# A change to a kernel

A Trainium2 kernel in raw Bass. Each change is traced through the code before it is run; then its result is given, and at the end why.

## The inputs

From the reference program:

~~~python
kernel_name = 'mk_xattn_ffn_d1_seqx_r4_040e11'
~~~

The reference program's inputs, by name, type and shape:

~~~text
x: float32 [128, 128, 256]
ctx_1024: float32 [128, 128, 256]
L0_xattn_Wq: float32 [256, 256]
L0_xattn_bq: float32 [256]
L0_xattn_Wk: float32 [256, 256]
L0_xattn_bk: float32 [256]
L0_xattn_Wv: float32 [256, 256]
L0_xattn_bv: float32 [256]
L0_xattn_Wo: float32 [256, 256]
L0_xattn_bo: float32 [256]
L0_ffn_router_w: float32 [32, 256]
L0_ffn_router_b: float32 [32]
L0_ffn_weights1: float32 [32, 256, 64]
L0_ffn_bias1: float32 [32, 64]
L0_ffn_weights2: float32 [32, 64, 256]
L0_ffn_bias2: float32 [32, 256]
~~~

## The kernel

This version passes the check below. Parts that the changes do not touch are left out, as marked.

~~~python
from contextlib import ExitStack
import numpy as np
import concourse.bass as bass
from concourse import mybir
F32 = mybir.dt.float32
F32R = mybir.dt.float32r
BF16 = mybir.dt.bfloat16
I32 = mybir.dt.int32
U32 = mybir.dt.uint32
ALU = mybir.AluOpType
ACT = mybir.ActivationFunctionType
AX = mybir.AxisListType
P = 128
HD = 16
QB = 4
ROW = 260
COL_TOKEN, COL_EXPERT, COL_MEAN, COL_RSTD = 256, 257, 258, 259
NOWHERE = 1 << 30
EPS = 1e-5
RING = 20
GP = 4
W1R = 5
W1C = 192
LAG = 6
DEEP = 4
AT_ONCE = 4
FIRST_PAGES = 40
SCALE = HD ** -0.5
HI_LO = ((0, 0), (0, 1), (1, 0))
ROUND = 1.5 * 2.0 ** 30
C_IDENT, C_TRI, C_MASK, C_SEL, C_DOWN, C_TOKEN, C_ONE = 0, 128, 256, 258, 262, 294, 298
C_ALL = 299
def constants():
    c = np.zeros((P, C_ALL), np.float32)
    p = np.arange(P)
    c[:, C_IDENT:C_IDENT + P] = np.eye(P)
    c[:, C_TRI:C_TRI + P] = p[:, None] < p[None, :]
    c[:, C_MASK:C_MASK + 2] = p[:, None] // HD % 2 == np.arange(2)
    c[:, C_SEL:C_SEL + 4] = -1.0 * (p[:, None] % 32 == np.arange(4))
    c[:, C_DOWN:C_DOWN + 32] = 32 - np.arange(32)
    c[:, C_TOKEN:C_TOKEN + QB] = p[:, None] + P * np.arange(QB)
    c[64, C_ONE] = 1.0
    return c
def build(nc, x, ctxT, wq, wk, wv, wo, bq, bk, bv, bo, wr, rb, w1, w2, consts, out):
    NB = x.shape[0]
    D = x.shape[2]
    NQ = NB // QB
    E = wr.shape[2]
    HID = w2.shape[0] - 1
    TOKENS = NB * P
    PAGES = -(-(TOKENS // P + E) // RING) * RING
    x_q = x.rearrange("(q b) t d -> q t b d", b=QB)
    out_rows = out.rearrange("b t d -> (b t) d")
    pages = nc.dram_tensor("pages", (PAGES * P, ROW), F32).ap()
    page_view = pages.rearrange("(n p) c -> p n c", p=P)
    ctx = ExitStack()
    with ctx:
        def sb(name, shape, dt=F32):
            return ctx.enter_context(nc.sbuf_tensor(name, [P] + shape, dt))
        def ps(name):
            return ctx.enter_context(nc.psum_tensor(name, [P, 512], F32))
        def sem(name):
            return ctx.enter_context(nc.semaphore(name))
        cst = sb("cst", [C_ALL])
        wqkv = sb("wqkv", [3, 2, 2, D], F32R)
        wo_s = sb("wo_s", [2, D])
        wr_s = sb("wr_s", [2, E])
        bq_s, bk_s = sb("bq_s", [2]), sb("bk_s", [2])
# ... lines 69 to 77 left out
        xn, xn2 = sb("xn", [QB, D]), sb("xn2", [QB, D])
        xnT = sb("xnT", [2, 2, QB * P], F32R)
        xn2T = sb("xn2T", [2, QB * P])
        cT = sb("cT", [2, QB * P])
        cHi, cLo = sb("cHi", [2, 2, QB * P], F32R), sb("cLo", [2, 2, QB * P], F32R)
        qk = sb("qk", [6144])
        qM = qk[:, 0:4096].rearrange("p (a m c t) -> p a m c t", a=2, m=2, c=2)
        kT = qk[:, 4096:6144].rearrange("p (a c t) -> p a c t", a=2, c=2)
        qMh = qM.bitcast(BF16).rearrange("p a m c (t w) -> p a m c t w", w=2)[:, :, :, :, :, 1]
        kTh = kT.bitcast(BF16).rearrange("p a c (t w) -> p a c t w", w=2)[:, :, :, :, 1]
        arena = sb("arena", [8192])
        pt = arena[:, 0:4096].rearrange("p (a g i k) -> p a g i k", a=2, g=4, i=4)
        vs = arena[:, 4096:8192].rearrange("p (a u h d) -> p a u h d", a=2, u=QB, h=16)
        wraw = arena[:, 0:6 * D].rearrange("p (w i d) -> p w i d", w=3, i=2)
        mx, mxT = sb("mx", [P], BF16), sb("mxT", [P], BF16)
        tr, inv, nrm, aT = sb("tr", [512]), sb("inv", [16]), sb("nrm", [2 * P]), sb("aT", [2, P])
# ... lines 94 to 118 left out
        w1p = cT[:, :, :].rearrange("p c t -> p (c t)")[:, 0:W1R * W1C].rearrange("p (n c) -> p n c", c=W1C)
        sc = [ps(f"sc{g}") for g in range(4)]
        mb = [ps("m0"), ps("m1")]
        pA, pB = ps("pA"), ps("pB")
        m1h = mb[1][:, :].bitcast(BF16)
        names = """ld_c0 ld_c1 ld_cst ld_wk ld_wq ld_wv ld_b ld_wo ld_wr ld_w1 ld_w2 fill fill0 fill1 fill2 fill3
          pool_init dve_init cst_ready mask_ready wk_hi wq_hi wv_hi wk_lo wq_lo wv_lo w2_zero ex_init
          bvT_done bvT_out bo_done bo_out rbT_done rbp_out rb4_out
          S_done T_done PV_done O_done V_done proj_done mxT_done xnT_done xn2T_done lg_done lgT_done rk_done
          exp_out V_out proj_out xnT_out xn2T_out lgs_out rk_out xn_out xn2_out
          max_out mxT_out tr_out inv_out nrm_out aT_out x2_out sq_out stat1_out agg1_out xnTl_out
# ... lines 130 to 134 left out
          scattered table_in page_in0 page_in1 page_in2 page_in3 page_in4 wrote0 wrote1 wrote2 wrote3 wrote4
          w1_out pn_out pT_done h_done y_done pT_out h_out po_out""".split()
        names += [f"ld_x{k}_{u}" for k in range(4) for u in range(QB)]
        S = {n: sem(n) for n in names}
        def after(eng, name, per, q, k):
            eng.wait_ge(S[name], q * per + k + 1)
        block = ctx.enter_context(nc.Block())
        def live(q):
            return 0 <= q < NQ
        def back(s, u, n):
            d, v = divmod(u - n, QB)
            return s + d, v
        def chunk_of(s, u):
            return (s + 2, 0) if u == 3 else (s + 1, u + 1)
        @block.sync
        def _(sp):
            def load_x(q, u):
                sp.dma_start(xs[:, q % 4, u], x[q * QB + u]).then_inc(S[f"ld_x{q % 4}_{u}"], 16)
            def load_ctx(q, c):
                if q >= 1:
                    after(sp, "ctx_out", 1, q - 1, 0)
                sp.dma_start(cT[:, c], ctxT[q, :, c]).then_inc(S[f"ld_c{c}"], 16)
            for u in range(QB):
                load_x(0, u)
            sp.dma_start(cst[:, :], consts).then_inc(S["ld_cst"], 16)
            load_ctx(0, 0)
            load_ctx(0, 1)
            sp.dma_start(wraw[:, 1], wk).then_inc(S["ld_wk"], 16)
            sp.dma_start(wraw[:, 0], wq).then_inc(S["ld_wq"], 16)
            sp.dma_start(wraw[:, 2], wv).then_inc(S["ld_wv"], 16)
            for dst, src in ((bq_s[:, :], bq), (bk_s[:, :], bk), (bv_s[:, :], bv), (bo_s[:, :], bo), (rb_s[:, :], rb)):
                sp.dma_start(dst, src).then_inc(S["ld_b"], 16)
            sp.dma_start(wo_s[:, :, :], wo).then_inc(S["ld_wo"], 16)
            for u in range(QB):
                load_x(1, u)
            sp.dma_start(wr_s[:, :, :], wr).then_inc(S["ld_wr"], 16)
            load_ctx(1, 0)
            load_ctx(1, 1)
            for u in range(QB):
                load_x(2, u)
            load_ctx(2, 0)
            load_ctx(2, 1)
            for u in range(QB):
                load_x(3, u)
            sp.wait_ge(S["pool_init"], 6)
            sp.dma_start(page_view[:, 0:FIRST_PAGES, :],
                         empty[:, :].unsqueeze(1).to_broadcast([P, FIRST_PAGES, ROW])).then_inc(S["fill"], 16)
            load_ctx(3, 0)
            load_ctx(3, 1)
            for q in range(NQ):
                for u in range(QB):
                    after(sp, "x2_out", 4, q, u)
                    if live(q + 4):
                        load_x(q + 4, u)
                    n = FIRST_PAGES + 4 * q + u
                    if n < PAGES:
                        sp.dma_start(page_view[:, n, :], empty[:, :]).then_inc(S[f"fill{q % 4}"], 16)
                    if u == 3 and live(q + 4):
                        load_ctx(q + 4, 0)
                    if u == 0 and q >= 1 and live(q + 3):
                        load_ctx(q + 3, 1)
                if q == 1:
                    sp.dma_start(w2s[64:P, :, :], empty[64:P, 0:D].unsqueeze(1).to_broadcast([64, E, D])).then_inc(S["w2_zero"], 16)
                if q == 5:
                    sp.wait_ge(S["w2_zero"], 16)
                    sp.dma_start(w2s[0:HID + 1, :, :], w2).then_inc(S["ld_w2"], 16)
            after(sp, "T_done", 16, NQ - 1, 15)
            sp.dma_start(w1s, w1).then_inc(S["ld_w1"], 16)
            sp.wait_ge(S["scattered"], 64 * NQ)
            with nc.allow_non_contiguous_dma(reason="one word of each page"):
                sp.dma_start(table, pages.rearrange("(n p) c -> n p c", p=P)[:, 0, COL_EXPERT:COL_EXPERT + 1]
                             .rearrange("n c -> c n").bitcast(I32)).then_inc(S["table_in"], 16)
            for n in range(0, PAGES, GP):
                g = n % RING // GP
                if n >= RING:
                    sp.wait_ge(S[f"wrote{g}"], n // RING * (16 * GP))
                sp.dma_start(pr[:, g * GP:(g + 1) * GP, :], page_view[:, n:n + GP, :]).then_inc(S[f"page_in{g}"], 16)
            for g in range(RING // GP):
                sp.wait_ge(S[f"wrote{g}"], 16 * GP * (PAGES // RING))
        @block.gpsimd
        def _(pool):
# ... lines 216 to 227 left out
            def rstd1(q):
                r, m, g = rs1[:, q % 2, :], nm1[:, q % 2, :], ag1[:, q % 2]
                after(pool, "agg1_out", 4, q, 3)
                if q >= 2:
                    after(pool, "xn_out", 2, q - 2, 1)
                pool.tensor_scalar(r, g[:, :, 1], EPS, None, ALU.add).then_inc(S["var1_out"], 1)
                after(pool, "var1_out", 1, q, 0)
                pool.tensor_tensor(r, r, half[:, :], ALU.pow).then_inc(S["pow1_out"], 1)
                after(pool, "pow1_out", 1, q, 0)
                pool.tensor_tensor(m, g[:, :, 0], r, ALU.mult).then_inc(S["mr1_out"], 1)
                after(pool, "mr1_out", 1, q, 0)
                pool.tensor_scalar(m, m, -1.0, None, ALU.mult).then_inc(S["rstd1_out"], 1)
# ... lines 240 to 253 left out
            def add_bo(q):
                if q == 0:
                    pool.wait_ge(S["bo_out"], 1)
                after(pool, "xn_out", 2, q, 1)
                pool.tensor_tensor(xs[:, q % 4], xs[:, q % 4], bo_s[:, :].unsqueeze(1).to_broadcast([P, QB, D]),
                                   ALU.add).then_inc(S["xb_out"], 1)
            def split(q):
                for c in range(2):
                    pool.wait_ge(S[f"ld_c{c}"], q * 16 + 16)
                if q >= 2:
                    after(pool, "V_done", 4, q - 2, 3)
                pool.tensor_copy(cHi[:, q % 2], cT[:, :, :]).then_inc(S["ctx_hi"], 1)
                after(pool, "ctx_hi", 1, q, 0)
                pool.tensor_tensor(cLo[:, q % 2], cT[:, :, :], cHi[:, q % 2].bitcast(F32), ALU.subtract).then_inc(S["ctx_out"], 1)
            def meta(q):
                if q == 0:
                    pool.wait_ge(S["ld_cst"], 16)
                    pool.tensor_copy(tok[:, :], cst[:, C_TOKEN:C_TOKEN + QB]).then_inc(S["tok_out"], 1)
                after(pool, "idx_out", 1, q, 0)
                pool.tensor_scalar(expert[:, :], idx[:, :], -1.0, float(E), ALU.mult, ALU.add).then_inc(S["expert_out"], 1)
                after(pool, "tok_out", 1, q, 0)
                pool.tensor_copy(row[:, q % 4, :, COL_TOKEN].bitcast(I32), tok[:, :])
                after(pool, "expert_out", 1, q, 0)
                pool.tensor_copy(row[:, q % 4, :, COL_EXPERT].bitcast(I32), expert[:, :]).then_inc(S["meta_out"], 1)
                pool.tensor_scalar(tok[:, :], tok[:, :], float(QB * P), None, ALU.add).then_inc(S["tok_out"], 1)
            def each(t):
                return t[:, :].unsqueeze(1).to_broadcast([P, QB, E])
            def fresh_pages(q):
                after(pool, "rk_out", 1, q, 0)
# ... lines 283 to 324 left out
                after(pool, "slot_int", 1, q, 0)
                after(pool, "meta_out", 1, q, 0)
                for u in range(QB):
                    pool.indirect_dma_start(
                        pages, bass.IndirectOffsetOnAxis(slot_i[:, u:u + 1], 0), row[:, q % 4, u, :], None,
                        bounds_check=last_slot, oob_is_err=False).then_inc(S["scattered"], 16)
            rstd1(0)
            split(0)
            split(1)
            for s in range(-1, NQ + 3):
                if live(s - 1):
                    rstd2(s - 1, 0)
                if live(s - 3):
                    place(s - 3)
                if live(s + 2):
                    rstd1(s + 2)
                if s >= 0 and live(s + 2):
                    split(s + 2)
                if live(s - 1):
                    rstd2(s - 1, 1)
# ... lines 345 to 355 left out
                    out_rows, bass.IndirectOffsetOnAxis(pr[:, r, COL_TOKEN:COL_TOKEN + 1].bitcast(U32), 0),
                    pr[:, r, 0:D], None, bounds_check=last_token, oob_is_err=False).then_inc(S[f"wrote{r // GP}"], 16)
        @block.scalar
        def _(act):
            act.wait_ge(S["ld_wk"], 16)
            act.activation(wqkv[:, 1, 0], wraw[:, 1], ACT.Copy).then_inc(S["wk_hi"], 1)
            act.wait_ge(S["ld_wq"], 16)
            act.activation(wqkv[:, 0, 0], wraw[:, 0], ACT.Copy, scale=SCALE).then_inc(S["wq_hi"], 1)
            act.wait_ge(S["ld_wv"], 16)
            act.activation(wqkv[:, 2, 0], wraw[:, 2], ACT.Copy).then_inc(S["wv_hi"], 1)
            def norm1(q, u):
                after(act, "rstd1_out", 1, q, 0)
                ins = act.activation(xn[:, u, :], xs[:, q % 4, u, :], ACT.Identity,
                                     scale=rs1[:, q % 2, u:u + 1], bias=nm1[:, q % 2, u:u + 1])
                if u % 2:
                    ins.then_inc(S["xn_out"], 1)
            def norm2(q, u):
                after(act, "rstd2_out", 2, q, u // 2)
                if u == 0:
                    after(act, "sq_out", 4, q, 2)
                ins = act.activation(xn2[:, u, :], row[:, q % 4, u, 0:D], ACT.Identity,
                                     scale=row[:, q % 4, u, COL_RSTD:COL_RSTD + 1],
                                     bias=row[:, q % 4, u, COL_MEAN:COL_MEAN + 1])
                if u % 2:
                    ins.then_inc(S["xn2_out"], 1)
            def squares(q, u):
                after(act, "x2_out", 4, q, u)
                act.activation(xn2[:, 2 * (u // 3), :], row[:, q % 4, u, 0:D], ACT.Square, scale=D ** -0.5,
                               accum_out=row[:, q % 4, u, COL_RSTD:COL_RSTD + 1]).then_inc(S["sq_out"], 1)
            def xnT_copy(q, h):
                after(act, "xnT_done", 2, q, h)
                act.activation(xnT[:, 0, :, 2 * P * h:2 * P * (h + 1)], pA[:, :].rearrange("p (c t) -> p c t", c=2),
                               ACT.Copy).then_inc(S["xnT_out"], 1)
            def xn2T_copy(q, h):
                after(act, "xn2T_done", 2, q, h)
                act.activation(xn2T[:, :, 2 * P * h:2 * P * (h + 1)], pA[:, :].rearrange("p (c t) -> p c t", c=2),
                               ACT.Copy).then_inc(S["xn2T_out"], 1)
            def exps(q, u):
                for g in range(4):
                    after(act, "T_done", 16, q, 4 * u + g)
                    act.activation(pt[:, u % 2, g].rearrange("p i k -> p (i k)"), sc[g][:, :], ACT.Exp).then_inc(S["exp_out"], 1)
            def v_copy(q, u):
                after(act, "V_done", 4, q, u)
                act.activation(vs[:, q % 2, u, :, 0:HD], sc[0][:, 0:D].rearrange("p (h d) -> p h d", d=HD),
                               ACT.Copy).then_inc(S["V_out"], 1)
            def proj_copy(q, n):
                after(act, "proj_done", 4, q, n)
                c = n % 2
                if n < 2:
                    ins = act.activation(kT[:, q % 2, c], pA[:, :], ACT.Identity, bias=bk_s[:, c:c + 1])
                else:
                    for m in range(2):
                        ins = act.activation(qM[:, q % 2, m, c], pA[:, :], ACT.Identity,
                                             scale=cst[:, C_MASK + m:C_MASK + m + 1], bias=bqm[:, m, c:c + 1])
                ins.then_inc(S["proj_out"], 1)
            def logits_copy(q):
                after(act, "lg_done", 1, q, 0)
                act.activation(lgs[:, :], sc[1][:, 0:P], ACT.Identity, bias=rbp[:, 0:1]).then_inc(S["lgs_out"], 1)
            def logits_across(q):
                after(act, "lgT_done", 1, q, 0)
                if q >= 1:
                    after(act, "eq_out", 1, q - 1, 0)
                act.activation(lg[:, :, :].rearrange("p u e -> p (u e)"), sc[1][:, 0:P], ACT.Copy).then_inc(S["lg_out"], 1)
            def rank_copy(q):
                after(act, "rk_done", 1, q, 0)
                if q >= 1:
                    after(act, "own_slots", 1, q - 1, 0)
                act.activation(rks[:, :], sc[1][:, 0:(QB + 1) * E], ACT.Copy).then_inc(S["rk_out"], 1)
            act.wait_ge(S["ld_b"], 80)
            for s in range(-2, NQ + 2):
                for u in range(QB):
                    if u < 2 and live(s + 1):
                        xnT_copy(s + 1, u)
                    if u >= 2 and live(s - 1):
                        xn2T_copy(s - 1, u - 2)
                    q2, u2 = back(s, u, 2)
                    if u == 0 and live(s + 1):
                        norm1(s + 1, 2)
                    if u in (1, 2) and live(s - 1):
                        norm2(s - 1, u)
                    if u == 3 and live(s + 2):
                        norm1(s + 2, 0)
                    if live(q2):
                        squares(q2, u2)
                    if live(s):
                        exps(s, u)
                    if live(s + 1):
                        v_copy(s + 1, u)
                    if u == 3 and live(s - 1):
                        if s == 1:
                            act.wait_ge(S["rbp_out"], 1)
                        logits_copy(s - 1)
                    if u == 0 and live(s - 2):
                        logits_across(s - 2)
                    if u == 2 and live(s - 2):
                        rank_copy(s - 2)
                    if u == 0 and live(s + 1):
                        norm1(s + 1, 3)
                    if u == 2 and live(s - 1):
                        norm2(s - 1, 3)
                    if u == 3 and live(s + 2):
                        norm1(s + 2, 1)
                    q, n = chunk_of(s, u)
                    if live(q):
                        if q == 0 and n == 2:
                            act.wait_ge(S["mask_ready"], 1)
                        proj_copy(q, n)
                    if u == 0 and live(s - 1):
                        norm2(s - 1, 0)
            def pnT_copy(n):
                after(act, "pT_done", 1, n, 0)
                act.activation(pnT[:, n % DEEP, :], sc[n % 2][:, 0:256], ACT.Copy).then_inc(S["pT_out"], 1)
            def h_copy(n):
                after(act, "h_done", 1, n, 0)
                act.activation(hT[0:HID, n % DEEP, :], sc[2 + n % 2][0:HID, 0:P], ACT.Relu,
                               bias=w1p[0:HID, n % W1R, 2 * HID:2 * HID + 1]).then_inc(S["h_out"], 1)
            for n in range(PAGES + 2):
                if n < PAGES:
# ... lines 474 to 477 left out
        def _(dve):
# ... lines 479 to 482 left out
            def own(name, value, ins):
                ins.then_inc(S[name], 1)
                dve.wait_ge(S[name], value)
            def stats1(q, batches):
                if batches[0] == 0 and q >= 2:
                    after(dve, "rstd1_out", 1, q - 2, 0)
                if q >= 1:
                    after(dve, "agg1_out", 4, q - 1, batches[-1])
                for u in batches:
                    dve.wait_ge(S[f"ld_x{q % 4}_{u}"], q // 4 * 16 + 16)
                    dve.bn_stats(st1[:, u, :], xs[:, q % 4, u, :]).then_inc(S["stat1_out"], 1)
                for u in batches:
                    after(dve, "stat1_out", 4, q, u)
                    dve.bn_aggr(ag1[:, q % 2, u, :], st1[:, u, :]).then_inc(S["agg1_out"], 1)
            def maxima(q, u, half_):
                after(dve, "S_done", 8, q, 2 * u + half_)
                for i in range(2):
                    g = 2 * half_ + i
                    ins = dve.tensor_reduce(mx[:, 32 * g:32 * g + 4], mb[i][:, :].rearrange("p (h k) -> p h k", h=4), AX.X, ALU.max)
                ins.then_inc(S["max_out"], 1)
            def residual(q, u):
                after(dve, "O_done", 4, q, u)
                if u == 0:
                    after(dve, "xb_out", 1, q, 0)
                    if q >= 4:
                        after(dve, "scattered", 64, q - 4, 63)
                dve.scalar_tensor_tensor(row[:, q % 4, u, 0:D], pB[:, 0:D], 1.0, xs[:, q % 4, u, :], ALU.mult, ALU.add,
                                         accum_out=row[:, q % 4, u, COL_MEAN:COL_MEAN + 1]).then_inc(S["x2_out"], 1)
            def mxT_copy(q, u):
                after(dve, "mxT_done", 4, q, u)
                dve.tensor_copy(mxT[:, :], m1h[:, 0:P]).then_inc(S["mxT_out"], 1)
            def xnT_lo(q, h):
                after(dve, "xnT_out", 2, q, h)
                hi, lo = (xnT[:, n, :, 2 * P * h:2 * P * (h + 1)] for n in range(2))
                dve.tensor_tensor(lo, pA[:, :].rearrange("p (c t) -> p c t", c=2), hi.bitcast(F32),
                                  ALU.subtract).then_inc(S["xnTl_out"], 1)
            def normalise(q, u):
                after(dve, "PV_done", 4, q, u)
                dve.transpose(tr[:, :], pB[:, :]).then_inc(S["tr_out"], 1)
                after(dve, "tr_out", 4, q, u)
                dve.reciprocal(inv[:, :], tr[:, :].rearrange("p (k r) -> p k r", r=32)[:, :, HD]).then_inc(S["inv_out"], 1)
                after(dve, "inv_out", 4, q, u)
                dve.tensor_tensor(nrm[:, :].rearrange("p (k m d) -> p m k d", m=2, d=HD),
                                  tr[:, :].rearrange("p (m k r) -> p m k r", m=2, r=32)[:, :, :, 0:HD],
                                  inv[:, :].rearrange("p (m k) -> p m k", m=2).unsqueeze(3).to_broadcast([P, 2, 8, HD]),
                                  ALU.mult).then_inc(S["nrm_out"], 1)
                after(dve, "nrm_out", 4, q, u)
                dve.transpose(aT[:, :, :].rearrange("p c t -> p (c t)"), nrm[:, :]).then_inc(S["aT_out"], 1)
            def over_e(t):
                return t[:, :].unsqueeze(2).to_broadcast([P, QB, E])
            def best(q):
                after(dve, "lg_out", 1, q, 0)
                own("top_out", q + 1, dve.tensor_reduce(top[:, :], lg[:, :, :], AX.X, ALU.max))
                dve.tensor_tensor(eq[:, :, :], lg[:, :, :], over_e(top), ALU.is_equal).then_inc(S["eq_out"], 1)
            def choose(q):
                down = cst[:, C_DOWN:C_DOWN + E].unsqueeze(1).to_broadcast([P, QB, E])
                after(dve, "eq_out", 1, q, 0)
                own("pick_out", q + 1, dve.tensor_tensor(eq[:, :, :], eq[:, :, :], down, ALU.mult))
                if q >= 1:
                    after(dve, "expert_out", 1, q - 1, 0)
                own("idx_out", q + 1, dve.tensor_reduce(idx[:, :], eq[:, :, :], AX.X, ALU.max))
                if q >= 1:
                    after(dve, "own_slots", 1, q - 1, 0)
                dve.tensor_tensor(hot[:, :, :], down, over_e(idx), ALU.is_equal).then_inc(S["hot_out"], 1)
            def scan(q):
                after(dve, "fresh_out", 1, q, 0)
                dve.tensor_tensor_scan(run[:, q % 2, :], fresh[:, :], zer[:, :], run[:, 1 - q % 2, E - 1:E],
                                       ALU.add, ALU.add).then_inc(S["scan_out"], 1)
            def slot_sum(q):
                after(dve, "own_slots", 1, q, 0)
                if q >= 1:
                    after(dve, "slot_int", 1, q - 1, 0)
                dve.tensor_reduce(slot[:, :], t1[:, :, :], AX.X, ALU.add).then_inc(S["slot_out"], 1)
            def low(w):
                dve.wait_ge(S[("wq_hi", "wk_hi", "wv_hi")[w]], 1)
                dve.scalar_tensor_tensor(wqkv[:, w, 1], wraw[:, w], SCALE if w == 0 else 1.0, wqkv[:, w, 0].bitcast(F32),
                                         ALU.mult, ALU.subtract).then_inc(S[("wq_lo", "wk_lo", "wv_lo")[w]], 1)
            def biases():
                dve.wait_ge(S["ld_b"], 16 * 5)
                for m in range(2):
                    ins = dve.tensor_scalar(bqm[:, m, :], bq_s[:, :], cst[:, C_MASK + m:C_MASK + m + 1], SCALE, ALU.mult, ALU.mult)
                ins.then_inc(S["mask_ready"], 1)
                dve.tensor_copy(rb4[:, :, :], rb_s[:, :].unsqueeze(1).to_broadcast([P, QB, E])).then_inc(S["rb4_out"], 1)
                dve.wait_ge(S["bvT_done"], 1)
                dve.tensor_copy(bvT[:, :, :].rearrange("p c t -> p (c t)"), pB[:, 0:2 * P]).then_inc(S["bvT_out"], 1)
                dve.wait_ge(S["rbT_done"], 1)
                dve.tensor_copy(rbp[:, :], sc[3][:, 0:1]).then_inc(S["rbp_out"], 1)
                dve.wait_ge(S["bo_done"], 1)
                dve.tensor_tensor(bo_s[:, :], bo_s[:, :], pB[:, 0:D], ALU.add).then_inc(S["bo_out"], 1)
            stats1(0, (0, 1, 2, 3))
            dve.wait_ge(S["ld_cst"], 16)
            dve.tensor_copy(ident_b[:, :], cst[:, C_IDENT:C_IDENT + P])
            dve.tensor_copy(tri_b[:, :], cst[:, C_TRI:C_TRI + P])
            dve.tensor_copy(sel_b[:, :, :], cst[:, C_SEL:C_SEL + 4].unsqueeze(2).to_broadcast([P, 4, P])).then_inc(S["cst_ready"], 1)
            low(1)
            low(0)
            low(2)
            for s in range(-2, NQ + 3):
                for u in range(QB):
                    q1, u1 = back(s, u, 1)
                    q2, u2 = back(s, u, 2)
                    qn, un = back(s, u, -1)
                    if live(s):
                        maxima(s, u, 1)
                    if live(q2):
                        residual(q2, u2)
                    if live(s):
                        mxT_copy(s, u)
                    if u < 2 and live(s + 1):
                        xnT_lo(s + 1, u)
                    if s == -1 and u == 0:
                        biases()
                    if live(q1):
                        normalise(q1, u1)
                    if live(qn):
                        maxima(qn, un, 0)
                    if u == 0:
                        if live(s + 3):
                            stats1(s + 3, (0,))
                        if live(s - 3):
                            slot_sum(s - 3)
                    if u == 1 and live(s - 2):
                        best(s - 2)
# ... lines 606 to 613 left out
            def page_norm(n, e):
                r = n % RING
                if n >= W1R:
                    after(dve, "h_out", 1, n - W1R, 0)
                dve.tensor_copy(w1p[:, n % W1R, 0:2 * HID + 1], w1s[:, bass.ds(e, 1), :].rearrange("p e h -> p (e h)")).then_inc(S["w1_out"], 1)
                if r % GP == 0:
                    dve.wait_ge(S[f"page_in{r // GP}"], n // RING * 16 + 16)
                if n >= DEEP:
                    after(dve, "pT_done", 1, n - DEEP, 0)
                dve.tensor_scalar(pn[:, n % DEEP, :], pr[:, r, 0:D], pr[:, r, COL_RSTD:COL_RSTD + 1],
                                  pr[:, r, COL_MEAN:COL_MEAN + 1], ALU.mult, ALU.add).then_inc(S["pn_out"], 1)
            def page_out(n):
                r = n % RING
                after(dve, "y_done", 1, n, 0)
                dve.scalar_tensor_tensor(pr[:, r, 0:D], mid[n % 4][:, 0:D], 0.0, pr[:, r, 0:D], ALU.max, ALU.add).then_inc(S["po_out"], 1)
            mid = [mb[0], mb[1], pA, pB]
            after(dve, "ctx_out", 1, NQ - 1, 0)
            dve.memset(w1p[:, :, 2 * HID + 1:W1C], 0.0)
# ... lines 632 to 640 left out
                if n >= LAG:
                    page_out(n - LAG)
        @block.tensor
        def _(pe):
            ident = cst[:, C_IDENT:C_IDENT + P]
            def transposes(q, h, src, name):
                for c in range(2):
                    for v in range(2):
                        ins = pe.transpose(pA[:, (2 * c + v) * P:(2 * c + v + 1) * P], src[:, 2 * h + v, c * P:(c + 1) * P], ident)
                ins.then_inc(S[name], 1)
            def project(q, n):
                c = n % 2
                w = 1 if n < 2 else 0
                for i in range(2):
                    for a, b in HI_LO:
                        src = (cHi, cLo)[b][:, q % 2] if n < 2 else xnT[:, b]
                        ins = pe.matmul(pA[:, :], wqkv[:, w, a, i, c * P:(c + 1) * P], src[:, i, :],
                                        start=(i == 0 and (a, b) == HI_LO[0]), stop=(i == 1 and (a, b) == HI_LO[-1]))
                ins.then_inc(S["proj_done"], 1)
            def values(q, u):
                for i in range(2):
                    for a, b in HI_LO:
                        ins = pe.matmul(sc[0][:, 0:D], (cHi, cLo)[a][:, q % 2, i, u * P:(u + 1) * P], wqkv[:, 2, b, i, :],
                                        start=(i == 0 and (a, b) == HI_LO[0]), stop=(i == 1 and (a, b) == HI_LO[-1]))
                ins.then_inc(S["V_done"], 1)
            def scores_for_max(q, u, half_):
                for j in range(4):
                    for i in range(2):
                        g, m, c = 2 * half_ + i, j // 2, j % 2
                        rows = slice(32 * g, 32 * g + 32)
                        ins = pe.matmul(mb[i][:, j * P:(j + 1) * P], qMh[rows, q % 2, m, c, u * P:(u + 1) * P],
                                        kTh[rows, q % 2, c, u * P:(u + 1) * P], start=True, stop=True)
                ins.then_inc(S["S_done"], 1)
            def max_transpose(q, u):
                after(pe, "max_out", 8, q, 2 * u + 1)
                pe.transpose(m1h[:, 0:P], mx[:, :], ident_b[:, :]).then_inc(S["mxT_done"], 1)
            def scores(q, u):
                for c in range(2):
                    for g in range(4):
                        rows = slice(32 * g, 32 * g + 32)
                        dst = sc[g][:, :].rearrange("p (m c t) -> p c m t", m=2, c=2)[:, c]
                        pe.matmul(dst, kT[rows, q % 2, c, u * P:(u + 1) * P], qM[rows, q % 2, :, c, u * P:(u + 1) * P],
                                  start=(c == 0), stop=False, skip_group_check=True)
            def subtract_max(q, u):
                after(pe, "mxT_out", 4, q, u)
                for pair in ((0, 1), (2, 3)):
                    for j in range(4):
                        for g in pair:
                            rows = slice(32 * g, 32 * g + 32)
                            ins = pe.matmul(sc[g][:, j * P:(j + 1) * P], sel_b[rows, j, :], mxT[rows, :],
                                            start=False, stop=True, skip_group_check=True)
                            if j == 3:
                                ins.then_inc(S["T_done"], 1)
            def attend(q, u):
                for j in range(4):
                    for g in range(4):
                        h = 8 * (j % 2) + 2 * g + j // 2
                        ins = pe.matmul(pB[32 * g:32 * g + 32, j * P:(j + 1) * P], vs[:, q % 2, u, h, :], pt[:, u % 2, g, j, :],
                                        start=True, stop=True)
                ins.then_inc(S["PV_done"], 1)
            def project_out(q, u):
                after(pe, "aT_out", 4, q, u)
                for i in range(2):
                    ins = pe.matmul(pB[:, 0:D], aT[:, i, :], wo_s[:, i, :], start=(i == 0), stop=(i == 1))
                ins.then_inc(S["O_done"], 1)
            def logits(q):
                for i in range(2):
                    for u in range(QB):
                        ins = pe.matmul(sc[1][32 * u:32 * u + 32, 0:P], wr_s[:, i, :], xn2T[:, i, u * P:(u + 1) * P],
                                        start=(i == 0), stop=(i == 1))
                ins.then_inc(S["lg_done"], 1)
            def logits_transpose(q):
                after(pe, "lgs_out", 1, q, 0)
                pe.transpose(sc[1][:, 0:P], lgs[:, :], ident).then_inc(S["lgT_done"], 1)
            def ranks(q):
                after(pe, "hot_out", 1, q, 0)
                for v in range(QB - 1):
                    pe.matmul(sc[1][:, (v + 1) * E:QB * E], ones_b[:, :], hot[:, v:v + 1].to_broadcast([P, QB - 1 - v, E]),
                              start=(v == 0), stop=False, skip_group_check=True)
                pe.matmul(sc[1][:, 0:QB * E], tri_b[:, :], hot[:, :, :], start=False, stop=True, skip_group_check=True)
                for v in range(QB):
                    ins = pe.matmul(sc[1][:, QB * E:(QB + 1) * E], ones_b[:, :], hot[:, v], start=False, stop=(v == QB - 1),
                                    skip_group_check=True)
                ins.then_inc(S["rk_done"], 1)
            def biases():
                pe.wait_ge(S["ld_b"], 80)
                for c in range(2):
                    ins = pe.transpose(pB[:, c * P:(c + 1) * P], bv_s[:, c * P:(c + 1) * P], ident)
                ins.then_inc(S["bvT_done"], 1)
                pe.wait_ge(S["rb4_out"], 1)
                pe.transpose(sc[3][:, 0:P], rb4[:, :, :].rearrange("p u e -> p (u e)"), ident).then_inc(S["rbT_done"], 1)
                pe.wait_ge(S["ld_wo"], 16)
                pe.wait_ge(S["bvT_out"], 1)
                for i in range(2):
                    ins = pe.matmul(pB[:, 0:D], bvT[:, i, :], wo_s[:, i, :], start=(i == 0), stop=(i == 1))
                ins.then_inc(S["bo_done"], 1)
            pe.wait_ge(S["ld_cst"], 16)
            pe.wait_ge(S["cst_ready"], 1)
            pe.wait_ge(S["wk_lo"], 1)
            pe.wait_ge(S["pool_init"], 3)
            for s in range(-2, NQ + 2):
                for u in range(QB):
# ... lines 743 to 745 left out
                    pq, n = chunk_of(s, u)
                    bq_, bn = chunk_of(*back(s, u, 1))
                    if live(s):
                        if live(q1 + 1):
                            after(pe, "V_out", 4, q1 + 1, u1)
                        else:
                            after(pe, "exp_out", 16, q1, 4 * u1 + 3)
                        if u == 0 and live(s - 2):
                            after(pe, "lgs_out", 1, s - 2, 0)
                        if u == 1 and live(s - 2):
                            after(pe, "lg_out", 1, s - 2, 0)
                        if u == 3 and live(s - 2):
                            after(pe, "rk_out", 1, s - 2, 0)
                        scores(s, u)
                    if u < 2 and live(s + 1):
                        if live(bq_):
                            after(pe, "proj_out", 4, bq_, bn)
                        after(pe, "xn_out", 2, s + 1, u)
                        transposes(s + 1, u, xn, "xnT_done")
                    if u >= 2 and live(s - 1):
                        if live(bq_):
                            after(pe, "proj_out", 4, bq_, bn)
                        after(pe, "xn2_out", 2, s - 1, u - 2)
                        transposes(s - 1, u - 2, xn2, "xn2T_done")
                    if s == -1 and u == 0:
                        biases()
                    if live(s):
                        max_transpose(s, u)
                    if live(q1):
                        if live(q2):
                            after(pe, "x2_out", 4, q2, u2)
                        if not live(s):
# ... lines 778 to 787 left out
                    if live(pq):
                        if u < 2 and live(s + 1):
                            after(pe, "xnT_out", 2, s + 1, u)
                            after(pe, "xnTl_out", 2, s + 1, u)
                        if u >= 2 and live(s - 1):
                            after(pe, "xn2T_out", 2, s - 1, u - 2)
                        elif u == 2:
                            after(pe, "proj_out", 4, bq_, bn)
                        if n == 0:
                            after(pe, "ctx_out", 1, pq, 0)
                        if pq == 0 and n == 2:
                            pe.wait_ge(S["wq_lo"], 1)
                        project(pq, n)
                    if live(s + 1):
                        if live(s):
                            after(pe, "exp_out", 16, s, 4 * u)
                        elif u:
                            after(pe, "V_out", 4, s + 1, u - 1)
                        else:
                            pe.wait_ge(S["wv_lo"], 1)
                        values(s + 1, u)
# ... lines 809 to 828 left out
            def page_transpose(n):
                if n >= 2:
                    after(pe, "pT_out", 1, n - 2, 0)
                after(pe, "pn_out", 1, n, 0)
                for c in range(2):
                    ins = pe.transpose(sc[n % 2][:, c * P:(c + 1) * P], pn[:, n % DEEP, c * P:(c + 1) * P], ident)
                ins.then_inc(S["pT_done"], 1)
            def page_first(n):
                after(pe, "w1_out", 1, n, 0)
                after(pe, "pT_out", 1, n, 0)
                if n >= 2:
                    after(pe, "h_out", 1, n - 2, 0)
                for i in range(2):
                    ins = pe.matmul(sc[2 + n % 2][:, 0:P], w1p[:, n % W1R, i * HID:i * HID + P],
                                    pnT[:, n % DEEP, i * P:(i + 1) * P], start=(i == 0), stop=(i == 1))
                ins.then_inc(S["h_done"], 1)
            def page_second(n, e):
                if n >= 4:
                    after(pe, "po_out", 1, n - 4, 0)
                after(pe, "h_out", 1, n, 0)
                pe.matmul(mid[n % 4][:, 0:D], hT[:, n % DEEP, :], w2s[:, bass.ds(e, 1), :].rearrange("p e d -> p (e d)"),
                          start=True, stop=True).then_inc(S["y_done"], 1)
            mid = [mb[0], mb[1], pA, pB]
            pe.wait_ge(S["ex_init"], 1)
            pe.wait_ge(S["ld_w2"], 16)
# ... lines 854 to 863 left out
def kernel(**inputs):
# ... lines 865 to 869 left out
    def columns(w):
        return w.T.reshape(d // P, P, -1).transpose(1, 0, 2)
    def per_feature(v):
        return v.reshape(d // P, P).T
    def on_all(v):
        return np.broadcast_to(v, (P,) + v.shape)
# ... lines 876 to 892 left out
    args = [nc.dram_tensor(k, v.shape, mybir.dt.from_np(v.dtype), kind="ExternalInput").ap() for k, v in arrays.items()]
    args.append(nc.dram_tensor("out", x.shape, F32, kind="ExternalOutput").ap())
# ... lines 895 to 898 left out
~~~

## The check

Each version is built for the chip and then run in the instruction-level simulator with its race detector on. The run must end, and the outputs must be finite and agree with the reference within bounds. A version can fail by a data race, a semaphore race, a deadlock, NaN or inf, wrong values, a read of memory that it has not written, or a refusal by the build. The simulator fills memory that was never written with NaN and refuses most reads of bytes that still belong to an earlier tile.

## Change 1, to the kernel above

~~~diff
--- before.py
+++ after.py
@@ -144,6 +144,10 @@
         def back(s, u, n):
             d, v = divmod(u - n, QB)
             return s + d, v
+        def proj_bank(q, n):
+            return (pA, pB, mb[0], mb[1])[n] if q == 0 else pA
+        def xnT_bank(q, h):
+            return sc[2 + h] if q == 0 else pA
         def chunk_of(s, u):
             return (s + 2, 0) if u == 3 else (s + 1, u + 1)
         @block.sync
@@ -154,14 +158,14 @@
                 if q >= 1:
                     after(sp, "ctx_out", 1, q - 1, 0)
                 sp.dma_start(cT[:, c], ctxT[q, :, c]).then_inc(S[f"ld_c{c}"], 16)
+            load_ctx(0, 0)
+            load_ctx(0, 1)
+            sp.dma_start(wraw[:, 1], wk).then_inc(S["ld_wk"], 16)
             for u in range(QB):
                 load_x(0, u)
             sp.dma_start(cst[:, :], consts).then_inc(S["ld_cst"], 16)
-            load_ctx(0, 0)
-            load_ctx(0, 1)
-            sp.dma_start(wraw[:, 1], wk).then_inc(S["ld_wk"], 16)
+            sp.dma_start(wraw[:, 2], wv).then_inc(S["ld_wv"], 16)
             sp.dma_start(wraw[:, 0], wq).then_inc(S["ld_wq"], 16)
-            sp.dma_start(wraw[:, 2], wv).then_inc(S["ld_wv"], 16)
             for dst, src in ((bq_s[:, :], bq), (bk_s[:, :], bk), (bv_s[:, :], bv), (bo_s[:, :], bo), (rb_s[:, :], rb)):
                 sp.dma_start(dst, src).then_inc(S["ld_b"], 16)
             sp.dma_start(wo_s[:, :, :], wo).then_inc(S["ld_wo"], 16)
@@ -328,8 +332,8 @@
                     pool.indirect_dma_start(
                         pages, bass.IndirectOffsetOnAxis(slot_i[:, u:u + 1], 0), row[:, q % 4, u, :], None,
                         bounds_check=last_slot, oob_is_err=False).then_inc(S["scattered"], 16)
+            split(0)
             rstd1(0)
-            split(0)
             split(1)
             for s in range(-1, NQ + 3):
                 if live(s - 1):
@@ -359,10 +363,10 @@
         def _(act):
             act.wait_ge(S["ld_wk"], 16)
             act.activation(wqkv[:, 1, 0], wraw[:, 1], ACT.Copy).then_inc(S["wk_hi"], 1)
+            act.wait_ge(S["ld_wv"], 16)
+            act.activation(wqkv[:, 2, 0], wraw[:, 2], ACT.Copy).then_inc(S["wv_hi"], 1)
             act.wait_ge(S["ld_wq"], 16)
             act.activation(wqkv[:, 0, 0], wraw[:, 0], ACT.Copy, scale=SCALE).then_inc(S["wq_hi"], 1)
-            act.wait_ge(S["ld_wv"], 16)
-            act.activation(wqkv[:, 2, 0], wraw[:, 2], ACT.Copy).then_inc(S["wv_hi"], 1)
             def norm1(q, u):
                 after(act, "rstd1_out", 1, q, 0)
                 ins = act.activation(xn[:, u, :], xs[:, q % 4, u, :], ACT.Identity,
@@ -384,7 +388,7 @@
                                accum_out=row[:, q % 4, u, COL_RSTD:COL_RSTD + 1]).then_inc(S["sq_out"], 1)
             def xnT_copy(q, h):
                 after(act, "xnT_done", 2, q, h)
-                act.activation(xnT[:, 0, :, 2 * P * h:2 * P * (h + 1)], pA[:, :].rearrange("p (c t) -> p c t", c=2),
+                act.activation(xnT[:, 0, :, 2 * P * h:2 * P * (h + 1)], xnT_bank(q, h)[:, :].rearrange("p (c t) -> p c t", c=2),
                                ACT.Copy).then_inc(S["xnT_out"], 1)
             def xn2T_copy(q, h):
                 after(act, "xn2T_done", 2, q, h)
@@ -402,10 +406,10 @@
                 after(act, "proj_done", 4, q, n)
                 c = n % 2
                 if n < 2:
-                    ins = act.activation(kT[:, q % 2, c], pA[:, :], ACT.Identity, bias=bk_s[:, c:c + 1])
+                    ins = act.activation(kT[:, q % 2, c], proj_bank(q, n)[:, :], ACT.Identity, bias=bk_s[:, c:c + 1])
                 else:
                     for m in range(2):
-                        ins = act.activation(qM[:, q % 2, m, c], pA[:, :], ACT.Identity,
+                        ins = act.activation(qM[:, q % 2, m, c], proj_bank(q, n)[:, :], ACT.Identity,
                                              scale=cst[:, C_MASK + m:C_MASK + m + 1], bias=bqm[:, m, c:c + 1])
                 ins.then_inc(S["proj_out"], 1)
             def logits_copy(q):
@@ -429,11 +433,14 @@
                     if u >= 2 and live(s - 1):
                         xn2T_copy(s - 1, u - 2)
                     q2, u2 = back(s, u, 2)
-                    if u == 0 and live(s + 1):
+                    if s == -2 and u == 2:
+                        for v in range(QB):
+                            norm1(0, v)
+                    if u == 0 and s >= 0 and live(s + 1):
                         norm1(s + 1, 2)
                     if u in (1, 2) and live(s - 1):
                         norm2(s - 1, u)
-                    if u == 3 and live(s + 2):
+                    if u == 3 and s >= -1 and live(s + 2):
                         norm1(s + 2, 0)
                     if live(q2):
                         squares(q2, u2)
@@ -449,11 +456,11 @@
                         logits_across(s - 2)
                     if u == 2 and live(s - 2):
                         rank_copy(s - 2)
-                    if u == 0 and live(s + 1):
+                    if u == 0 and s >= 0 and live(s + 1):
                         norm1(s + 1, 3)
                     if u == 2 and live(s - 1):
                         norm2(s - 1, 3)
-                    if u == 3 and live(s + 2):
+                    if u == 3 and s >= -1 and live(s + 2):
                         norm1(s + 2, 1)
                     q, n = chunk_of(s, u)
                     if live(q):
@@ -514,7 +521,7 @@
             def xnT_lo(q, h):
                 after(dve, "xnT_out", 2, q, h)
                 hi, lo = (xnT[:, n, :, 2 * P * h:2 * P * (h + 1)] for n in range(2))
-                dve.tensor_tensor(lo, pA[:, :].rearrange("p (c t) -> p c t", c=2), hi.bitcast(F32),
+                dve.tensor_tensor(lo, xnT_bank(q, h)[:, :].rearrange("p (c t) -> p c t", c=2), hi.bitcast(F32),
                                   ALU.subtract).then_inc(S["xnTl_out"], 1)
             def normalise(q, u):
                 after(dve, "PV_done", 4, q, u)
@@ -557,16 +564,18 @@
                 dve.wait_ge(S[("wq_hi", "wk_hi", "wv_hi")[w]], 1)
                 dve.scalar_tensor_tensor(wqkv[:, w, 1], wraw[:, w], SCALE if w == 0 else 1.0, wqkv[:, w, 0].bitcast(F32),
                                          ALU.mult, ALU.subtract).then_inc(S[("wq_lo", "wk_lo", "wv_lo")[w]], 1)
-            def biases():
+            def query_masks():
                 dve.wait_ge(S["ld_b"], 16 * 5)
                 for m in range(2):
                     ins = dve.tensor_scalar(bqm[:, m, :], bq_s[:, :], cst[:, C_MASK + m:C_MASK + m + 1], SCALE, ALU.mult, ALU.mult)
                 ins.then_inc(S["mask_ready"], 1)
                 dve.tensor_copy(rb4[:, :, :], rb_s[:, :].unsqueeze(1).to_broadcast([P, QB, E])).then_inc(S["rb4_out"], 1)
+            def biases():
                 dve.wait_ge(S["bvT_done"], 1)
                 dve.tensor_copy(bvT[:, :, :].rearrange("p c t -> p (c t)"), pB[:, 0:2 * P]).then_inc(S["bvT_out"], 1)
                 dve.wait_ge(S["rbT_done"], 1)
                 dve.tensor_copy(rbp[:, :], sc[3][:, 0:1]).then_inc(S["rbp_out"], 1)
+            def output_bias():
                 dve.wait_ge(S["bo_done"], 1)
                 dve.tensor_tensor(bo_s[:, :], bo_s[:, :], pB[:, 0:D], ALU.add).then_inc(S["bo_out"], 1)
             stats1(0, (0, 1, 2, 3))
@@ -575,8 +584,9 @@
             dve.tensor_copy(tri_b[:, :], cst[:, C_TRI:C_TRI + P])
             dve.tensor_copy(sel_b[:, :, :], cst[:, C_SEL:C_SEL + 4].unsqueeze(2).to_broadcast([P, 4, P])).then_inc(S["cst_ready"], 1)
             low(1)
+            low(2)
             low(0)
-            low(2)
+            query_masks()
             for s in range(-2, NQ + 3):
                 for u in range(QB):
                     q1, u1 = back(s, u, 1)
@@ -590,12 +600,14 @@
                         mxT_copy(s, u)
                     if u < 2 and live(s + 1):
                         xnT_lo(s + 1, u)
-                    if s == -1 and u == 0:
-                        biases()
+                    if s == 0 and u == 0:
+                        output_bias()
                     if live(q1):
                         normalise(q1, u1)
                     if live(qn):
                         maxima(qn, un, 0)
+                    if s == -1 and u == 3:
+                        biases()
                     if u == 0:
                         if live(s + 3):
                             stats1(s + 3, (0,))
@@ -644,9 +656,10 @@
         def _(pe):
             ident = cst[:, C_IDENT:C_IDENT + P]
             def transposes(q, h, src, name):
+                bank = xnT_bank(q, h) if name == "xnT_done" else pA
                 for c in range(2):
                     for v in range(2):
-                        ins = pe.transpose(pA[:, (2 * c + v) * P:(2 * c + v + 1) * P], src[:, 2 * h + v, c * P:(c + 1) * P], ident)
+                        ins = pe.transpose(bank[:, (2 * c + v) * P:(2 * c + v + 1) * P], src[:, 2 * h + v, c * P:(c + 1) * P], ident)
                 ins.then_inc(S[name], 1)
             def project(q, n):
                 c = n % 2
@@ -654,7 +667,7 @@
                 for i in range(2):
                     for a, b in HI_LO:
                         src = (cHi, cLo)[b][:, q % 2] if n < 2 else xnT[:, b]
-                        ins = pe.matmul(pA[:, :], wqkv[:, w, a, i, c * P:(c + 1) * P], src[:, i, :],
+                        ins = pe.matmul(proj_bank(q, n)[:, :], wqkv[:, w, a, i, c * P:(c + 1) * P], src[:, i, :],
                                         start=(i == 0 and (a, b) == HI_LO[0]), stop=(i == 1 and (a, b) == HI_LO[-1]))
                 ins.then_inc(S["proj_done"], 1)
             def values(q, u):
@@ -729,6 +742,7 @@
                 ins.then_inc(S["bvT_done"], 1)
                 pe.wait_ge(S["rb4_out"], 1)
                 pe.transpose(sc[3][:, 0:P], rb4[:, :, :].rearrange("p u e -> p (u e)"), ident).then_inc(S["rbT_done"], 1)
+            def output_bias():
                 pe.wait_ge(S["ld_wo"], 16)
                 pe.wait_ge(S["bvT_out"], 1)
                 for i in range(2):
@@ -756,9 +770,11 @@
                             after(pe, "lg_out", 1, s - 2, 0)
                         if u == 3 and live(s - 2):
                             after(pe, "rk_out", 1, s - 2, 0)
+                        if s == 0 and u == 0:
+                            pe.wait_ge(S["rbp_out"], 1)
                         scores(s, u)
                     if u < 2 and live(s + 1):
-                        if live(bq_):
+                        if live(bq_) and s >= 0:
                             after(pe, "proj_out", 4, bq_, bn)
                         after(pe, "xn_out", 2, s + 1, u)
                         transposes(s + 1, u, xn, "xnT_done")
@@ -767,8 +783,8 @@
                             after(pe, "proj_out", 4, bq_, bn)
                         after(pe, "xn2_out", 2, s - 1, u - 2)
                         transposes(s - 1, u - 2, xn2, "xn2T_done")
-                    if s == -1 and u == 0:
-                        biases()
+                    if s == 0 and u == 0:
+                        output_bias()
                     if live(s):
                         max_transpose(s, u)
                     if live(q1):
@@ -791,13 +807,15 @@
                             after(pe, "xnTl_out", 2, s + 1, u)
                         if u >= 2 and live(s - 1):
                             after(pe, "xn2T_out", 2, s - 1, u - 2)
-                        elif u == 2:
+                        elif u == 2 and s >= 0:
                             after(pe, "proj_out", 4, bq_, bn)
                         if n == 0:
                             after(pe, "ctx_out", 1, pq, 0)
                         if pq == 0 and n == 2:
                             pe.wait_ge(S["wq_lo"], 1)
                         project(pq, n)
+                    if s == -1 and u == 3:
+                        biases()
                     if live(s + 1):
                         if live(s):
                             after(pe, "exp_out", 16, s, 4 * u)
~~~

### Trace

1. The hunks in order:
- New `proj_bank` (q 0: pA, pB, mb[0], mb[1]; otherwise pA) and `xnT_bank` (q 0: sc[2], sc[3]; otherwise pA).
- Sync: ctx and wk load before x and cst; wv before wq.
- Pool: `split(0)` before `rstd1(0)`.
- Scalar: wv_hi before wq_hi; `xnT_copy` and `proj_copy` read the new banks; all four `norm1(0, v)` move to (s,u)=(-2,2); the old `norm1` sites are guarded.
- Vector: `xnT_lo` bank; `biases` split into `query_masks` (before the loop), `biases` at (-1,3), `output_bias` at (0,0); `low` order 1, 2, 0.
- Tensor: banks in `transposes` and `project`; `output_bias` split off to (0,0); wait on `rbp_out` before `scores(0,0)`; two `proj_out` waits dropped for s < 0; `biases` at (-1,3).

2. Loads and weights. `load_ctx(0, c)` has no wait, and each load keeps its own semaphore. `load_ctx(1, 0)` waits for ctx_out 1, which `split(0)` gives from ld_c0 and ld_c1 alone. Scalar produces wk_hi, wv_hi, wq_hi; Vector consumes `low(1)`, `low(2)`, `low(0)`. Tensor asks wk_lo before its loop, wv_lo before `values(0,0)`, wq_lo before `project(0,2)`. Both orders match, so no cycle forms. `wraw` lies under `pt`, whose first write is `exps(0,0)`. That needs T_done, reached after `project(0,2)` waited on wq_lo. `low(0)` is the last reader of `wraw` on Vector, so the overlay stays protected.

3. `norm1` for q = 0. At (-2,2) Scalar waits rstd1_out 1 and writes xn rows 0..3; xn_out rises at v=1 and v=3, to 2. At (-2,3) the guard `s >= -1` blocks a repeat; at (-1,0) `s >= 0` blocks rows 2 and 3. At (-1,3), `norm1(1,0)` and `norm1(1,1)` run, and at (0,0) rows 2 and 3 follow, giving xn_out 4. Does (-1,3) overwrite xn too early? Scalar waited xnT_done 2 in `xnT_copy(0,1)` at (-1,1), so Tensor had read all rows. `rstd1(2)` still waits xn_out 2 before reusing rs1 slot 0. The counts agree for q = 0 and q = 1, and later q uses the old sites.

4. Tensor through the start: `project(0,0)`→pA at (-2,3). (-1,0): transposes→sc[2], waits xnT_out 1 and xnTl_out 1, `project(0,1)`→pB, `values(0,0)`→sc[0]. (-1,1): transposes→sc[3], waits xnT_out 2, xnTl_out 2, wq_lo, `project(0,2)`→mb[0]. (-1,2): `project(0,3)`→mb[1]. (-1,3): `project(1,0)`→pA, then `biases`. The removed `proj_out` waits protected pA; sc[2], sc[3], pB, mb[0] and mb[1] have no earlier live contents at these writes. The xnT data for `project(0,3)` is complete from the waits at (-1,1).

5. Is pA free for `project(1,0)`? Scalar runs `proj_copy(0,0)` at (-2,3), before `xnT_copy(0,0)` at (-1,0). The Trainium skill's TensorE page calls the Scalar queue strict FIFO, and xnT_out is posted by an engine instruction behind the copy. Tensor took xnT_out 2 before reaching this write. The old last reader, `proj_copy(0,3)`, now reads mb[1], so pA needs less than before. Closed by `after(pe, "xnT_out", 2, s + 1, u)`.

6. Can the score maxima overwrite mb[0] or mb[1] while Scalar still reads a projection? The call sites of `scores_for_max` are in left-out lines. Its operands do settle the need: j=3 reads `qMh[rows, 0, 1, 1, ...]`, written by `proj_copy(0,3)`, whose proj_out value is 4. The passing version needed that ordering, and no printed deletion falls at (-1,3) or supplied value 4. The value 4 comes after the reads of mb[0] and mb[1] by chunks 2 and 3, so the same data dependency covers the bank reuse.

7. `biases` at (-1,3) writes pB[0:256] and sc[3][0:128]. pB was read by `proj_copy(0,1)` at Scalar (-1,0), before `xnT_copy(0,1)`, hence before xnT_out 2. sc[3] was read by `xnT_copy(0,1)` and `xnT_lo(0,1)`; Tensor waited both counts at (-1,1). rb4_out comes from `query_masks`, before the Vector loop. Its bq_s, rb_s and cst reads have ld_b 80 and ld_cst 16. `proj_copy(0,2)` still waits mask_ready before bqm.

8. Vector at (-1,3) runs `maxima(0,0,0)`, then copies bvT and rbp. Could Tensor at (0,0), waiting rbp_out, withhold S_done? `max_transpose(0,0)` asks max_out 2 with no printed score call before it in (0,0), so both halves of (0,0) belong to an earlier trip. Tensor `biases` itself waits only for loads and rb4_out. Vector can thus finish rbp_out, then `scores(0,0)` overwrites sc[3] after that read; sc[2] was freed by xnT_out and xnTl_out. No cycle appears here.

9. Output bias. Tensor at (0,0) waits ld_wo and bvT_out, writes pB, then does `max_transpose(0,0)`. Vector at (0,0) passes `mxT_copy(0,0)` and `xnT_lo(1,0)`, then waits bo_done. bo_done is issued before that max transpose, and up to it Tensor does not wait on this Vector read. Is pB read before `attend(0,0)` at (0,1)? `max_transpose(0,1)` precedes that block and waits max_out 4, given by `maxima(0,1,1)` on Vector after `output_bias`. The two are ordered.

10. bo_out is now later; does Pool block something it needs? The exact call of `add_bo` is in left-out lines, but the printed loop puts `rstd1(s+2)` ahead of that gap. At its earliest, trip s=-1, `rstd1(1)` is issued and `split(1)` preceded the loop. Vector needs xnT_out(1,0) for its part of (0,0), fed by rstd1_out 2. `residual(0,0)` at (0,2) waits xb_out after that. The chain is acyclic on the printed order.

11. Return to the normal banks. `transposes(1,0)` at (0,0) uses pA and waits proj_out 5, since bq_, bn = 1, 0 and s >= 0 holds. `project(1,1)` then waits xnT_out 3 and xnTl_out 3, so both readers of pA are done. xn2 transposes select pA by name, matching `xn2T_copy`; at q=0 they do not stray into sc[2]. At (NQ-2, 3), `norm1(NQ,·)` is blocked by live(). Middle and last trips equal the earlier schedule.

12. Legality and bits: every new bank is [P,512] F32, and the readers are Scalar and Vector. Each `project` group starts with start=True in its own bank. `scores` restarts sc[3] with start at c=0, so leftover bits do not enter. Storage of bvT, rb4 and rbp is declared in left-out lines; an overlay there cannot be checked.

13. Weighing: no printed access loses its ordering and no wait cycle was found. The riskiest new access is `output_bias` reading pB just ahead of `attend(0,0)`; `after(pe, "max_out", 8, q, 2 * u + 1)` closes it. The remaining risk is in unprinted declarations and call sites. The forecast is a pass.

Verdict before the run: it passes the check (chance of passing: 82 in 100).

### Result

The version passed the check. It also gave the right result on a Trainium2 chip.

## Why change 1 passed

A near version failed with a data race:

~~~text
PsumBankConflict: PSUM bank conflict (core 0): PE WRITE(sc3) and the earlier DVE READ(sc3) both use PSUM bank 3, partitions 0-31, and nothing orders them: the earlier instruction is DVE instruction #40 and engine PE is only synchronized with DVE instructions through #38.
Prior Instruction I-7540 : DVE TensorCopy wait:S[rbT_done]>=1 out=[dt.float32@rbp_set:[[1, 128], [1, 1]]] in=[dt.float32@sc3_set:[[512, 128], [1, 1]]]  update:S[rbp_out]++1
[cut]
~~~

From that version to this one:

~~~diff
--- before.py
+++ after.py
@@ -771,4 +771,6 @@
                         if u == 3 and live(s - 2):
                             after(pe, "rk_out", 1, s - 2, 0)
+                        if s == 0 and u == 0:
+                            pe.wait_ge(S["rbp_out"], 1)
                         scores(s, u)
                     if u < 2 and live(s + 1):
~~~

The weak point is `sc[3]`. Vector's `biases` reads it with `dve.tensor_copy(rbp[:, :], sc[3][:, 0:1])`, and Tensor's `scores(0, 0)` writes the same bank.

In the kernel before change 1 Vector ran `biases` at (-1,0), ahead of `xnT_lo(0, 1)`. Tensor's later wait for `xnTl_out` 2 therefore covered that read without naming it.

Change 1 moves `biases` to (-1,3), behind both `xnT_lo` calls. The `xnTl_out` waits no longer cover it. Tensor's next waits that would cover Vector work this late, `bvT_out` in `output_bias` and `max_out` 2 in `max_transpose(0, 0)`, come after `scores(0, 0)`. `bvT_out` is also raised before the `rbp` copy.

The added `pe.wait_ge(S["rbp_out"], 1)` directly before `scores(s, u)` orders the pair. The near version lacks only this wait. Its message names PE WRITE(sc3) against Vector instruction #40, the TensorCopy that updates `rbp_out`, with Tensor synchronized only through #38.

The code and the message decide the case. The Trainium skill's PSUM page agrees: two engines on one bank and quadrant must be kept apart by a semaphore, and the hardware does not arbitrate. The wait closes no cycle, because Tensor issued `bvT_done` and `rbT_done` at (-1,3), before reaching it.

The trace in hindsight. The forecast was right. Step 8 decided it: it follows Vector to `rbp_out` and places the `scores(0,0)` overwrite of `sc[3]` after that read, with no cycle. Steps 4 and 7 cover the earlier uses of that bank. The recounts hold: `proj_out` 5 and `xnT_out` 3 in step 11, `max_out` 4 in step 9, and removed `proj_out` waits of 1, 2 and 3, so none supplied the 4 of step 6. Step 13 ranks the `pB` read as riskiest, while the near run shows the `sc[3]` pair. Steps 6, 8, 10 and 12 rested partly on left-out call sites or declarations; the pass settles those doubts for the simulator, and the correct chip run agrees.

To carry over. When a one-time PSUM read is moved later on its engine's queue, check which later semaphore of that engine used to cover it, and that the next writer of the bank still waits on something issued at or after the read.
